# A change to a kernel

A Trainium2 kernel in raw Bass. Each change is traced through the code before it is run; then its result is given, and at the end why.

## The inputs

From the reference program:

~~~python
kernel_name = 'mk_gps_d1_gnn_r8_9b73bc'
~~~

The reference program's inputs, by name, type and shape:

~~~text
x: float32 [1250, 512]
src: int32 [21250]
dst: int32 [21250]
L0_gnn_gate_W: float32 [512, 4]
L0_gnn_gate_b: float32 [4]
L0_gnn_Wl: float32 [4, 2, 512, 512]
L0_gnn_bl: float32 [4, 2, 512]
L0_gnn_Wr: float32 [4, 2, 512, 512]
L0_mix_w_qkv: float32 [512, 1536]
L0_mix_w_out: float32 [512, 512]
L0_mix_b_out: float32 [512]
L0_ffn_gate_w: float32 [16, 512]
L0_ffn_expert_bias: float32 [16]
L0_ffn_shared_gate_up: float32 [1024, 512]
L0_ffn_shared_down: float32 [512, 512]
L0_ffn_expert_gate_up: float32 [16, 1024, 512]
L0_ffn_expert_down: float32 [16, 512, 512]
~~~

## The kernel

This version passes the check below. Parts that the changes do not touch are left out, as marked.

~~~python
import math
from contextlib import ExitStack
import concourse.bass as bass
from concourse import mybir
from concourse.alu_op_type import AluOpType as ALU
F32, F32R, BF16 = mybir.dt.float32, mybir.dt.float32r, mybir.dt.bfloat16
I16, I32, U32 = mybir.dt.int16, mybir.dt.int32, mybir.dt.uint32
ACT = mybir.ActivationFunctionType
AX = mybir.AxisListType
P = 128
N, D, E = 1250, 512, 21250
NT = math.ceil(N / P)
NP = NT * P
LAST = N - (NT - 1) * P
KD = D // P
CHUNKS = [(0, 428), (428, 426), (854, 426)]
EPS = 1e-5
ET = math.ceil(E / P)
EFULL = E // P
ETAIL = E - EFULL * P
WIN = 32
NW = NP // WIN
VISITS = 6
LONG = 3 * NW
ETP = ET + VISITS
KEY = 1312
WC = NT * WIN
PAIR_AFTER_Q = {2 * p + 1: p for p in range(6)}
PAIR_AFTER_KV = {i: 6 + i for i in range(NT)}
PAIR_AFTER_O = {2 * q + 1: 16 + q for q in range(4)}
GE = 4
HP = 4
VW = 130
NE, TOPK, FF = 16, 3, 512
GU = 2 * FF
ROUTED = (TOPK * N + NE * P) // P
TILES = NT + ROUTED
ROW = 528
GCOL, SCOL, TCOL = D, D + 4, D + 8
WB = GU // P + D // P
RB = 4
PREP_BANKS = (4, 6, 7)
DUMP = N
def program(nc, x, src, dst, gate_w, gate_b, wl, bl, wr, w_qkv, w_out, b_out, ffn_gate, ffn_bias,
            sh_gu, sh_dn, ex_gu, ex_dn, out):
    ctx = ExitStack()
    base = (nc.sbuf_base + 63) // 64 * 64
    def at(name, shape, dtype, offset):
        return nc.alloc_sbuf_tensor_at(name, shape, dtype, offset=base + offset)
    size = {F32: 4, F32R: 4, BF16: 2, I16: 2, I32: 4, U32: 4}
    place = [0]
    def here(name, shape, dtype):
        n = size[dtype]
        for s in shape[1:]:
            n *= s
        t = at(name, shape, dtype, place[0])
        place[0] += (n + 31) // 32 * 32
        assert base + place[0] <= nc.sbuf_usable_end, (name, place[0])
        return t
    ident = here("ident", [P, P], F32)
    ones_row = here("ones_row", [1, P], F32)
# ... lines 62 to 67 left out
    b1 = here("b1", [P, GE * KD], F32)
    bounds_i = here("bounds_i", [1, 3 * NW + 1], I32)
    ones_r = here("ones_r", [P, 2], F32R)
    fill = here("fill", [P, ROW], F32)
    place[0] = X0 = (place[0] + 255) // 256 * 256
    X = here("X", [P, NT, D], F32)
    XN = here("XN", [P, NT, D], F32)
    XT = here("XT", [P, KD, NP], F32)
    AT = here("AT", [P, NT, NP], I16)
    R0 = place[0]
    XN_L = at("XN_L", [P, NT, D], F32R, X0 + NT * D * 4)
    K = here("K", [P, NT, D], F32)
    V = here("V", [P, NT, HP, VW], F32)
    QT = here("QT", [P, KD, NP], F32)
    W0 = place[0]
    WQKV = here("WQKV", [P, KD, 3 * D], F32)
    WO = at("WO", [P, KD, D], F32, W0)
    expo = [here(f"expo{i}", [P, 512], F32) for i in range(2)]
    KVB = here("KVB", [P, HP, P], F32)
    KSB = here("KSB", [P, HP, P], F32)
# ... lines 88 to 105 left out
    place[0] = R0
# ... lines 107 to 114 left out
    row_f = here("row_f", [1, 3 * NW], F32)
    row_d = here("row_d", [1, NW], F32)
    place[0] = R0
    GT = here("GT", [P, KD, NP], F32)
    XN_H = at("XN_H", [P, NT, D], F32R, place[0])
    HT = here("HT", [P, KD, NP], F32)
    place[0] += 512
    W4 = [here(f"W{n}", [P, KD, D], F32) for n in ("l1", "r1", "l2", "r2")]
    b2 = here("b2", [1, D], F32)
    t1 = [here(f"t1_{i}", [P, D], F32) for i in range(2)]
    GH = here("GH", [P, NT, D], F32R)
    GL = at("GL", [P, NT, D], F32R, X0 + NT * D * 4)
    conv = [here(f"conv{i}", [P, NT, P], F32R) for i in range(2)]
    conv_low = here("conv_low", [P, NT, P], F32R)
    place[0] = X0 + NT * D * 4
    GUW = [here(f"GUW{s}", [P, 2, KD, GU], F32R) for s in "HL"]
    DNW = [here(f"DNW{s}", [P, 2, KD, D], F32R) for s in "HL"]
    raw = here("raw", [P, WB, D], F32)
# ... lines 133 to 146 left out
    XR = here("XR", [P, NT, ROW], F32)
# ... lines 148 to 158 left out
    M = here("M", [P, NT + 1, NE], F32)
# ... lines 160 to 167 left out
    upper = here("upper", [P, P], F32)
    ones2 = here("ones2", [P, P], F32)
    B = [ctx.enter_context(nc.psum_tensor(f"B{i}", [P, 512], F32)) for i in range(8)]
    slots = nc.dram_tensor("slots", [(TILES + 1) * P, ROW], F32, kind="Internal").ap()
    def sem(name):
        return ctx.enter_context(nc.semaphore(name))
    ready = {n: sem(n) for n in (
# ... lines 175 to 178 left out
        "at_pe", "den_done", "at_done", "o_pe", "o_done", "mix_setup",
        "hot_ready", "lhot_ready", "long_pe", "long_done", "at_ready", "win_pe", "win_done",
        "xn_h", "xn_l", "conv_done", "conv_l", "ag_low_pe", "ag_pe", "ag_inv", "ag_scaled", "ag_tpe", "ag_done",
        "h_pe", "h_done", "g_pe", "g_h", "g_done", "e_pe", "e_scaled", "e_gated", "e_done", "e_chain",
        "f_var", "f_std", "f_xn", "f_tpe", "f_tdone", "f_lg", "f_aff", "f_sel", "f_rank", "f_slots",
        "fill_made", "f_consts", "f_filled", "f_small", "f_placed", "f_shared", "f_base", "fgt_pe", "fgt_done",
        "prep_pe", "prep_h", "prep_l", "xg_in", "xt_tpe", "xt_h", "xt_l", "gate_pe", "up_pe",
        "sig_done", "hid_done", "h_tpe", "ht_h", "ht_l", "dn_pe", "y_done", "y_added", "y_free", "meta_done",
        "t_chain", "xg_read", "f_nt", "waited",
    )}
    w_in = [sem(f"w_in{i}") for i in range(4)]
    raw_in = [sem(f"raw_in{i}") for i in range(WB // RB)]
    S = ready
    block = ctx.enter_context(nc.Block())
    def cols(n):
        return slice(n * P, (n + 1) * P)
    def wait_first(eng, name, value):
        eng.wait_ge(S[name], value)
        eng.sem_inc(S["waited"], 1)
    def bank4(b):
        return B[b][:, :].rearrange("p (k n) -> p k n", k=KD)
    def experts(eng, tile):
        eng.wait_ge(S["f_nt"], 1)
        with eng.Fori(0, NE) as e:
            n = eng.value_load(nt_i[0:1, bass.ds(e, 1)], min_val=1, max_val=NT)
            tile(e, True)
            with eng.If(n > 1):
                with eng.Fori(1, n):
                    tile(e, False)
        n = eng.value_load(nt_i[0:1, NE:NE + 1], min_val=1, max_val=NT)
        with eng.Fori(0, n):
            tile(None, False)
    @block.sync
    def _(sp):
# ... lines 213 to 225 left out
        per = 8
# ... lines 227 to 230 left out
        sp.wait_ge(S["k_pe"], NT)
        sp.wait_ge(S["v_pe"], NT)
        sp.dma_start(WO[:, :, :], w_out.rearrange("(k p) n -> p k n", p=P)).then_inc(S["wqkv_in"], 16)
        mats = [wl[:, 0], wr[:, 0], wl[:, 1], wr[:, 1]]
        sp.wait_ge(S["o_pe"], NT)
        with sp.Fori(0, GE) as e:
            for m, (freed, per) in enumerate((("h_pe", 12), ("h_pe", 12), ("g_pe", NT), ("e_pe", NT))):
                sp.wait_ge(S[freed], e * per + 1)
                sp.dma_start(W4[m][:, :, :], mats[m][bass.ds(e, 1)].rearrange("o (k p) n -> p (o k) n", p=P)).then_inc(w_in[m], 16)
            sp.dma_start(b2[:, :], bl[bass.ds(e, 1), 1, :]).then_inc(w_in[3], 16)
        sp.wait_ge(S["e_done"], GE * NT + 2)
        sp.wait_ge(S["conv_done"], (GE + 1) * NT + 2)
        for r in range(WB // RB):
            w = sh_gu[r * RB * P:(r + 1) * RB * P, :] if r < 2 else sh_dn
            sp.dma_start(raw[:, r * RB:(r + 1) * RB, :], w.rearrange("(q p) d -> p q d", p=P)).then_inc(raw_in[r], 16)
# ... lines 246 to 250 left out
        sp.wait_ge(S["f_consts"], 1)
        sp.dma_start(slots[0:NP, :].rearrange("(t p) c -> p t c", p=P), XR[:, :, :]).then_inc(S["f_shared"], 16)
        def raw_blocks(e, r):
            w = ex_gu[bass.ds(e, 1), r * RB * P:(r + 1) * RB * P, :] if r < 2 else ex_dn[bass.ds(e, 1)]
            sp.dma_start(raw[:, r * RB:(r + 1) * RB, :], w.rearrange("o (q p) d -> p (o q) d", p=P)).then_inc(raw_in[r], 16)
# ... lines 256 to 262 left out
        def next_rows():
            g = sp.snap(tile_no, min_val=0, max_val=TILES - 1)
            sp.wait_ge(S["xt_tpe"], g + 1)
            sp.wait_ge(S["xg_read"], g + 1)
            sp.dma_start(xg[:, :], slots[bass.ds(g * P + P, P), :]).then_inc(S["xg_in"], 16)
            sp.reg_add(tile_no, tile_no, 1)
        sp.wait_ge(S["f_nt"], 1)
# ... lines 270 to 291 left out
    def _(pool):
        done = [0]
        def link(ins):
            done[0] += 1
            ins.then_inc(S["pool_chain"], 1)
            pool.wait_ge(S["pool_chain"], done[0])
# ... lines 298 to 301 left out
        link(pool.memset(e_raw[:, :, 1, :], 8191))
        pool.sem_inc(S["edge_fill"], 1)
        link(pool.memset(ones_r[:, :].bitcast(F32), 1.0))
        link(pool.memset(ident[:, :], 0.0))
        link(pool.affine_select(out=ident[:, :], in_=ident[:, :], compare_op=ALU.not_equal, fill=1.0,
                                base=0, pattern=[[-1, P]], channel_multiplier=1))
        link(pool.memset(valid[:, :], 1.0))
        link(pool.affine_select(out=valid[:, :], in_=valid[:, :], compare_op=ALU.is_ge, fill=0.0,
                                base=N - 1, pattern=[[-P, NT]], channel_multiplier=-1))
# ... lines 311 to 323 left out
        for e in range(GE):
            pool.dma_start(b1_rows[e * KD:(e + 1) * KD, :],
                           bl[e, 0].rearrange("(k p) -> k p", p=P)).then_inc(S["small_in"], 16)
        pool.dma_start(gw[:, :, :], gate_w.rearrange("(k p) n -> p k n", p=P)).then_inc(S["small_in"], 16)
        pool.dma_start(gb[:, :], gate_b.partition_broadcast(P)).then_inc(S["small_in"], 16)
# ... lines 329 to 340 left out
        for i in range(NT):
            pool.wait_ge(S["xn_h"], i + 1)
            pool.tensor_tensor(XN_L[:, i, :], XN[:, i, :], XN_H[:, i, :].bitcast(F32), ALU.subtract).then_inc(S["xn_l"], 1)
        pool.sem_inc(S["e_done"], 2)
        with pool.Fori(0, GE) as e:
            for i in range(NT):
                pool.wait_ge(S["e_gated"], e * NT + i + 3)
                pool.tensor_tensor(X[:, i, :], X[:, i, :], t1[i % 2][:, :], ALU.add).then_inc(S["e_done"], 1)
        pool.wait_ge(S["e_done"], GE * NT + 2)
        pool.wait_ge(S["conv_done"], (GE + 1) * NT + 2)
        link(pool.memset(XR[:, :, D:ROW], 0.0))
        pool.memset(XR[:, :, GCOL + TOPK:GCOL + TOPK + 1], 1.0)
        pool.iota(XR[:, :, SCOL + TOPK], pattern=[[P, NT]], base=0, channel_multiplier=1, **imprecise)
# ... lines 354 to 359 left out
        link(pool.affine_select(out=upper[:, :], in_=upper[:, :], compare_op=ALU.is_gt, fill=0.0,
                                base=0, pattern=[[1, P]], channel_multiplier=-1))
# ... lines 362 to 371 left out
        pool.reg_mov(tile_no, 0)
        def tile(scatter=None):
            g = pool.snap(tile_no, min_val=0, max_val=TILES - 1)
            if scatter is not None:
                r = P if scatter < NT - 1 else LAST
                for k in range(TOPK):
                    pool.indirect_dma_start(
                        out=slots, out_offset=bass.IndirectOffsetOnAxis(ap=sl_u[0:r, k, scatter:scatter + 1], axis=0),
                        in_=XR[0:r, scatter, :], in_offset=None).then_inc(S["f_placed"], 16)
            add_rows(g)
            pool.reg_add(tile_no, tile_no, 1)
        def add_rows(g):
            wait_first(pool, "y_done", g + 2)
            pool.indirect_dma_start(
                out=out, out_offset=bass.IndirectOffsetOnAxis(ap=y_tok[:, 0:1], axis=0),
                in_=y[:, :], in_offset=None, compute_op=ALU.add).then_inc(S["y_added"], 16)
            pool.wait_ge(S["y_added"], g * 16 + 16)
            pool.sem_inc(S["y_free"], 1)
# ... lines 390 to 397 left out
        add_rows(pool.snap(tile_no, min_val=NT + NE, max_val=TILES))
    @block.scalar
    def _(act):
# ... lines 401 to 409 left out
        def window_pair(p):
            for w in (2 * p, 2 * p + 1):
                act.wait_ge(S["win_pe"], w + 1)
                act.activation(AT[:, :, w * WIN:(w + 1) * WIN],
                               B[6 + w % 2][:, 0:WC].rearrange("p (a w) -> p a w", a=NT), ACT.Copy).then_inc(S["win_done"], 1)
# ... lines 415 to 422 left out
        for i in range(NT):
# ... lines 424 to 430 left out
            act.activation(V[:, i, :, 0:P], B[4 + i % 2][:, :].rearrange("p (h m) -> p h m", h=HP),
                           ACT.Copy).then_inc(S["v_done"], 1)
            window_pair(PAIR_AFTER_KV[i])
        act.wait_ge(S["kv_pe"], HP)
        for n in range(12):
# ... lines 436 to 439 left out
            else:
                act.wait_ge(S["at_done"], n - 1)
            act.activation(expo[n % 2][:, 0:w], B[2 + n % 2][:, 0:w], ACT.Copy, bias=1e-6).then_inc(S["den_done"], 1)
            if n < NT:
                act.activation(XN_H[:, n, :], XN[:, n, :], ACT.Copy).then_inc(S["xn_h"], 1)
        for i in sorted(PAIR_AFTER_O):
            window_pair(PAIR_AFTER_O[i])
        act.wait_ge(S["at_ready"], 1)
        for i in range(2):
            act.activation(conv[i][:, :, :], AT[:, :, cols(i)], ACT.Copy).then_inc(S["conv_done"], 1)
        for i in range(NT):
            act.wait_ge(S["ag_inv"], i + 1)
            if i >= 2:
                act.wait_ge(S["ag_tpe"], i - 1)
            act.activation(t1[i % 2][:, :], B[4 + i % 2][:, :], ACT.Copy, scale=inv_nat[:, i:i + 1]).then_inc(S["ag_scaled"], 1)
            act.activation(conv[i % 2][:, :, :], AT[:, :, cols((i + 2) % NT)], ACT.Copy).then_inc(S["conv_done"], 1)
        act.wait_ge(S["ag_tpe"], NT)
        act.sem_inc(S["h_done"], 2)
        act.wait_ge(S["small_in"], 16 * (GE + 3))
        with act.Fori(0, GE) as e:
            for n in range(12):
                (c, w), j = CHUNKS[n // KD], n % KD
                wait_first(act, "h_pe", e * 12 + n + 2)
                act.activation(HT[:, j, c:c + w], B[n % 2][:, 0:w], ACT.Relu,
                               bias=b1[:, bass.ds(e * KD + j, 1)]).then_inc(S["h_done"], 1)
            for i in range(NT):
                act.wait_ge(S["g_pe"], e * NT + i + 2)
                act.activation(GH[:, i, :], B[2 + i % 2][:, :], ACT.Copy).then_inc(S["g_h"], 1)
            for i in range(NT):
                act.wait_ge(S["e_pe"], e * NT + i + 2)
                act.wait_ge(S["e_done"], e * NT + i + 1)
                act.activation(t1[i % 2][:, :], B[4 + i % 2][:, :], ACT.Copy,
                               scale=inv_nat[:, i:i + 1]).then_inc(S["e_scaled"], 1)
                act.activation(conv[i % 2][:, :, :], AT[:, :, cols((i + 2) % NT)], ACT.Copy).then_inc(S["conv_done"], 1)
        act.wait_ge(S["f_var"], 1)
        act.activation(rstd[:, 1, :], rstd[:, 0, :], ACT.Sqrt).then_inc(S["f_std"], 1)
        act.preload_act_table(ACT.Sigmoid)
        for q in range(WB):
            act.wait_ge(S["prep_pe"], q + 1)
            dest = GUW[0][:, 0, :, cols(q)] if q < GU // P else DNW[0][:, 0, :, cols(q - GU // P)]
            act.activation(dest, bank4(PREP_BANKS[q % 3]), ACT.Copy).then_inc(S["prep_h"], 1)
            if 1 <= q <= NT:
                act.wait_ge(S["f_tpe"], q)
                act.activation(xft[(q - 1) % 2][:, :, :], bank4((q - 1) % 2), ACT.Copy).then_inc(S["f_tdone"], 1)
        act.wait_ge(S["xt_tpe"], 1)
        act.activation(xt[0][:, :, :], bank4(2), ACT.Copy).then_inc(S["xt_h"], 1)
        act.wait_ge(S["f_lg"], NT)
        act.activation(aff[:, :, :], B[3][:, 0:NT * NE].rearrange("p (t e) -> p t e", e=NE),
                       ACT.Sigmoid).then_inc(S["f_aff"], 1)
        def xt_high(n):
            act.wait_ge(S["xt_tpe"], n)
            act.activation(xt[0][:, :, :], bank4(2), ACT.Copy).then_inc(S["xt_h"], 1)
        act.sem_inc(S["y_done"], 1)
        tile_no = act.alloc_register("act_tile")
        act.reg_mov(tile_no, 0)
        def rows(g):
            act.wait_ge(S["dn_pe"], g + 1)
            act.wait_ge(S["meta_done"], g + 2)
            act.wait_ge(S["y_free"], g + 1)
            act.activation(y[:, :], B[5][:, :], ACT.Copy, scale=y_gate[:, 0:1]).then_inc(S["y_done"], 1)
        def tile(e, first):
            g = act.snap(tile_no, min_val=0, max_val=TILES - 1)
            par = None if e is None else (e + 1) & 1
            def blocks(*qs):
                for q in qs if first else ():
                    wait_first(act, "prep_pe", e * WB + (WB + q + 1))
                    if q < GU // P:
                        dest = GUW[0][:, bass.ds(par, 1), :, cols(q)]
                    else:
                        dest = DNW[0][:, bass.ds(par, 1), :, cols(q - GU // P)]
                    act.activation(dest.rearrange("p o k n -> p (o k) n"), bank4(PREP_BANKS[q % 3]),
                                   ACT.Copy).then_inc(S["prep_h"], 1)
# ... lines 512 to 523 left out
        rows(act.snap(tile_no, min_val=NT + NE, max_val=TILES))
    @block.vector
    def _(dve):
        done = [0]
        def link(ins):
            done[0] += 1
            ins.then_inc(S["chain"], 1)
            dve.wait_ge(S["chain"], done[0])
# ... lines 532 to 564 left out
        T = B[2][:, :].rearrange("p (g k t) -> p g k t", g=2, k=2)
# ... lines 566 to 612 left out
        def feature(n, dest, e_tile, bank, exp_sem, done_sem):
            dve.wait_ge(S[exp_sem], n + 1)
            link(dve.tensor_scalar(e_tile, e_tile, 1.0, None, ALU.min))
            dve.scalar_tensor_tensor(dest, bank, 0.0, e_tile, op0=ALU.max, op1=ALU.add).then_inc(S[done_sem], 1)
        def one_hots(slot, v, tile_col, window):
            dve.tensor_scalar(low1[:, slot, v, :], iota_low[:, :], lowT[:, tile_col], None, ALU.is_equal)
            return dve.tensor_scalar(key1[:, slot, v, :], iota_key[:, :], keyT[:, tile_col],
                                     neg_win[:, window], ALU.subtract, ALU.is_equal)
        def hot_pair(p):
            for w in (2 * p, 2 * p + 1):
                lo = dve.value_load(bounds_i[0:1, w:w + 1], min_val=0, max_val=ET - 1)
                if w >= 2:
                    dve.wait_ge(S["win_pe"], w - 1)
                for v in range(VISITS):
                    one_hots(w % 2, v, bass.ds(lo + v, 1), slice(w, w + 1)).then_inc(S["hot_ready"], 1)
# ... lines 628 to 656 left out
        with dve.If(long > 0):
            more = dve.alloc_register("dve_more")
            dve.reg_mov(more, 1)
            with dve.Fori(0, NW) as w:
                at = dve.value_load(bounds_i[0:1, bass.ds(w + NW, 1)], min_val=VISITS, max_val=ETP - 1)
                end = dve.value_load(bounds_i[0:1, bass.ds(w + 2 * NW, 1)], min_val=VISITS, max_val=ETP - 1)
                with dve.If(end > at):
                    with dve.Fori(at, end) as t:
                        m = dve.snap(more, min_val=1, max_val=NW * ET)
                        one_hots(0, 0, bass.ds(t, 1), bass.ds(w, 1)).then_inc(S["lhot_ready"], 1)
                        dve.wait_ge(S["long_pe"], m)
                        part = AT[:, :, bass.ds(w * WIN, WIN)]
# ... lines 669 to 673 left out
        def low_counts(n, i):
            with dve.If(long > 0):
                dve.wait_ge(S["conv_done"], n + 1)
                dve.wait_ge(S["ag_low_pe"], n + 1)
                dve.tensor_tensor(conv_low[:, :, :], AT[:, :, cols(i)], conv[i % 2][:, :, :].bitcast(F32), ALU.subtract)\
                    .then_inc(S["conv_l"], 1)
        for i in range(NT):
            low_counts(i, i)
            dve.wait_ge(S["ag_pe"], i + 1)
            link(dve.tensor_scalar(inv_nat[:, i:i + 1], B[2 + i % 2][:, 0:1], 1.0, None, ALU.max))
            dve.reciprocal(inv_nat[:, i:i + 1], inv_nat[:, i:i + 1]).then_inc(S["ag_inv"], 1)
            if i >= 1:
                dve.wait_ge(S["ag_tpe"], i)
                dve.tensor_copy(GT[:, :, cols(i - 1)], bank4((i - 1) % 2)).then_inc(S["ag_done"], 1)
        dve.wait_ge(S["ag_tpe"], NT)
        dve.tensor_copy(GT[:, :, cols(NT - 1)], bank4((NT - 1) % 2)).then_inc(S["ag_done"], 1)
        dve.sem_inc(S["g_done"], 2)
        dve.sem_inc(S["e_gated"], 2)
        with dve.Fori(0, GE) as e:
            for i in range(NT):
                dve.wait_ge(S["g_h"], e * NT + i + 1)
                dve.tensor_tensor(GL[:, i, :], B[2 + i % 2][:, :], GH[:, i, :].bitcast(F32), ALU.subtract).then_inc(S["g_done"], 1)
            for i in range(NT):
                low_counts(e * NT + (i + NT), i)
                dve.wait_ge(S["e_scaled"], e * NT + i + 1)
                dve.tensor_tensor(t1[i % 2][:, :], t1[i % 2][:, :], B[6 + i % 2][:, :], ALU.add).then_inc(S["e_chain"], 1)
                dve.wait_ge(S["e_chain"], e * NT + i + 1)
                dve.tensor_scalar(t1[i % 2][:, :], t1[i % 2][:, :], 0.0,
                                  coef[:, i, bass.ds(e, 1)], ALU.max, ALU.mult).then_inc(S["e_gated"], 1)
        dve.wait_ge(S["e_done"], GE * NT + 2)
        normalise(XR, "f_var", "f_std", "f_xn")
        def low_part(dest_l, dest_h, bank, done_sem):
            return dve.tensor_tensor(dest_l, bank, dest_h.bitcast(F32), ALU.subtract).then_inc(S[done_sem], 1)
        dve.wait_ge(S["fgt_pe"], 1)
        dve.tensor_copy(fgT[:, :, :], B[2][:, 0:KD * NE].rearrange("p (k e) -> p k e", e=NE)).then_inc(S["fgt_done"], 1)
# ... lines 709 to 712 left out
        STEPS = 8
        def gates(n, c):
            def step(k, ins):
                ins.then_inc(S["t_chain"], 1)
                dve.wait_ge(S["t_chain"], c + k)
# ... lines 718 to 789 left out
            def blocks(*qs):
                for q in qs if first else ():
                    dve.wait_ge(S["prep_h"], e * WB + (WB + q + 1))
                    ws, qq = (GUW, q) if q < GU // P else (DNW, q - GU // P)
                    pair = [w[:, bass.ds(par, 1), :, cols(qq)].rearrange("p o k n -> p (o k) n") for w in ws]
                    low_part(pair[1], pair[0], bank4(PREP_BANKS[q % 3]), "prep_l")
# ... lines 796 to 818 left out
    def _(pe):
        def product(bank, pairs, start=True, stop=True):
            todo = []
            for a, b in pairs:
                if isinstance(a, tuple):
                    todo += [(a[0], b[0]), (a[0], b[1]), (a[1], b[0])]
                else:
                    todo.append((a, b))
            for n, (a, b) in enumerate(todo):
                last = pe.matmul(bank, a, b, start=start and n == 0, stop=stop and n == len(todo) - 1)
            return last
        pe.wait_ge(S["edge_keys"], 1)
        pe.wait_ge(S["consts"], 1)
        T = B[2][:, :].rearrange("p (g k t) -> p g k t", g=2, k=2)
# ... lines 833 to 857 left out
        def window_pair(p):
            for w in (2 * p, 2 * p + 1):
                lo_h, b = w % 2, B[6 + w % 2][:, 0:WC]
                if w >= 2:
                    pe.wait_ge(S["win_done"], w - 1)
                for v in range(VISITS):
                    pe.wait_ge(S["hot_ready"], w * VISITS + v + 1)
                    last = pe.matmul(b, low1[:, lo_h, v, :], key1[:, lo_h, v, :], start=v == 0, stop=v == VISITS - 1)
                last.then_inc(S["win_pe"], 1)
# ... lines 867 to 926 left out
        def aggregate(n, i, bank, high, low, ones=None):
            def products(counts, parts, a, stop):
                for part in parts:
                    last = pe.matmul(bank, counts[:, a, :], part[:, a, :], start=False if started else True,
                                     stop=stop and part is parts[-1], skip_group_check=True)
                    started.append(1)
                return last
            started = []
            pe.wait_ge(S["conv_done"], n + 1)
            for a in range(NT - 1):
                products(conv[i % 2], (high, low), a, False)
            with pe.If(long > 0):
                pe.wait_ge(S["conv_l"], n + 1)
                for a in range(NT):
                    last = products(conv_low, (high,), a, False)
                if ones is None:
                    last.then_inc(S["ag_low_pe"], 1)
            if ones is not None:
                for a in range(NT):
                    pe.matmul(ones, conv[i % 2][:, a, :], ones_r[:, :], start=a == 0, stop=False, skip_group_check=True)
                with pe.If(long > 0):
                    for a in range(NT):
                        last = pe.matmul(ones, conv_low[:, a, :], ones_r[:, :], start=False, stop=False,
                                         skip_group_check=True)
                    last.then_inc(S["ag_low_pe"], 1)
            return products(conv[i % 2], (high, low), NT - 1, True)
        def transpose_rows_out(i):
            pe.wait_ge(S["ag_scaled"], i + 1)
            if i >= 2:
                pe.wait_ge(S["ag_done"], i - 1)
            for k in range(KD):
                last = pe.transpose(B[i % 2][:, cols(k)], t1[i % 2][:, cols(k)], ident[:, :])
            last.then_inc(S["ag_tpe"], 1)
        pe.wait_ge(S["xn_l"], NT)
        pe.sem_inc(S["ag_low_pe"], 1)
        for i in range(NT):
            if i < 2:
                pe.wait_ge(S["o_done"], NT - 1 + i)
            else:
                pe.wait_ge(S["ag_scaled"], i - 1)
            aggregate(i, i, B[4 + i % 2][:, :], XN_H, XN_L, ones=B[2 + i % 2][:, 0:2]).then_inc(S["ag_pe"], 1)
            if i >= 1:
                transpose_rows_out(i - 1)
        transpose_rows_out(NT - 1)
        pe.wait_ge(S["ag_done"], NT)
        pe.sem_inc(S["h_pe"], 1)
        pe.sem_inc(S["g_pe"], 1)
        pe.sem_inc(S["e_pe"], 1)
        with pe.Fori(0, GE) as e:
            for m in range(2):
                pe.wait_ge(w_in[m], e * 16 + 16)
            for n in range(12):
                (c, w), j = CHUNKS[n // KD], n % KD
                pe.wait_ge(S["h_done"], e * 12 + n + 1)
                product(B[n % 2][:, 0:w], [(W4[0][:, k, cols(j)], GT[:, k, c:c + w]) for k in range(KD)]
                        + [(W4[1][:, k, cols(j)], XT[:, k, c:c + w]) for k in range(KD)]).then_inc(S["h_pe"], 1)
            pe.wait_ge(S["h_done"], e * 12 + 14)
            pe.wait_ge(w_in[2], e * 16 + 16)
            for i in range(NT):
                pe.wait_ge(S["g_done"], e * NT + i + 1)
                product(B[2 + i % 2][:, :], [(HT[:, k, cols(i)], W4[2][:, k, :]) for k in range(KD)])\
                    .then_inc(S["g_pe"], 1)
            pe.wait_ge(S["g_done"], e * NT + NT + 2)
            pe.wait_ge(w_in[3], e * 32 + 32)
            for i in range(NT):
                pe.wait_ge(S["e_gated"], e * NT + i + 1)
                product(B[6 + i % 2][:, :], [(HT[:, k, cols(i)], W4[3][:, k, :]) for k in range(KD)]
                        + [(ones_row[:, :], b2[:, :])])
                aggregate(e * NT + (i + NT), i, B[4 + i % 2][:, :], GH, GL).then_inc(S["e_pe"], 1)
        pe.wait_ge(S["e_gated"], GE * NT + 2)
        pe.wait_ge(S["f_small"], 32)
        for k in range(KD):
# ... lines 999 to 1002 left out
        def weight_block(q):
            for k in range(KD):
                last = pe.transpose(B[PREP_BANKS[q % 3]][:, cols(k)], raw[:, q, cols(k)], ident[:, :])
            last.then_inc(S["prep_pe"], 1)
        def logits(i):
            pe.wait_ge(S["f_tdone"], i + 1)
            product(B[3][:, i * NE:(i + 1) * NE], [(xft[i % 2][:, k, :], fgT[:, k, :]) for k in range(KD)])\
                .then_inc(S["f_lg"], 1)
# ... lines 1011 to 1022 left out
        def transpose_rows(n):
            pe.wait_ge(S["xg_in"], n * 16)
            for k in range(KD):
                last = pe.transpose(B[2][:, cols(k)], xg[:, cols(k)], ident[:, :])
            last.then_inc(S["xt_tpe"], 1)
# ... lines 1028 to 1036 left out
        def split_product(bank, rows, weights, after):
            for k in range(KD):
                for n, (a, b) in enumerate(((0, 0), (0, 1), (1, 0))):
                    last = pe.matmul(bank, rows[a][:, k, :], weights[b](k), start=k == 0 and n == 0,
                                     stop=k == KD - 1 and n == 2)
                if k < KD - 1:
                    after(k)
            return last
        def down(g, after=lambda k: None):
            pe.wait_ge(S["ht_l"], g + 1)
            pe.wait_ge(S["y_done"], g + 1)
            par = pe.snap(previous, min_val=0, max_val=1)
            split_product(B[5][:, :], ht, [lambda k, w=w: w[:, bass.ds(par, 1), k, :].rearrange("p o n -> p (o n)")
                                           for w in DNW], after).then_inc(S["dn_pe"], 1)
            after(KD - 1)
# ... lines 1052 to 1055 left out
            def block(q):
                if first:
                    if q % RB == 0:
                        pe.wait_ge(raw_in[q // RB], e * 16 + 32)
                    pe.wait_ge(S["prep_l"], e * WB + (WB + q - 2))
                    weight_block(q)
# ... lines 1062 to 1079 left out
        down(pe.snap(tile_no, min_val=NT + NE, max_val=TILES))
    ctx.close()
_INS = ["x", "src", "dst", "L0_gnn_gate_W", "L0_gnn_gate_b", "L0_gnn_Wl", "L0_gnn_bl", "L0_gnn_Wr",
        "L0_mix_w_qkv", "L0_mix_w_out", "L0_mix_b_out", "L0_ffn_gate_w", "L0_ffn_expert_bias",
        "L0_ffn_shared_gate_up", "L0_ffn_shared_down", "L0_ffn_expert_gate_up", "L0_ffn_expert_down"]
def kernel(**inputs):
# ... lines 1086 to 1090 left out
    for name in _INS:
        a = np.ascontiguousarray(inputs[name])
        arrays[f"in_{name}"] = a
        args.append(nc.dram_tensor(f"in_{name}", a.shape, mybir.dt.from_np(a.dtype), kind="ExternalInput").ap())
    args.append(nc.dram_tensor("out_rows", (N + P, D), F32, kind="ExternalOutput").ap())
# ... lines 1096 to 1099 left out
~~~

## The check

Each version is built for the chip and then run in the instruction-level simulator with its race detector on. The run must end, and the outputs must be finite and agree with the reference within bounds. A version can fail by a data race, a semaphore race, a deadlock, NaN or inf, wrong values, a read of memory that it has not written, or a refusal by the build. The simulator fills memory that was never written with NaN and refuses most reads of bytes that still belong to an earlier tile.

## Change 1, to the kernel above

~~~diff
--- before.py
+++ after.py
@@ -15,6 +15,11 @@
 KD = D // P
 CHUNKS = [(0, 428), (428, 426), (854, 426)]
 EPS = 1e-5
+CW = CHUNKS[0][1]
+STEPS1 = len(CHUNKS) * 2 * KD
+RING = 4
+GRING = 3
+SLAB = (("WH", D), ("WL", D), ("XH", CW), ("XL", CW))
 ET = math.ceil(E / P)
 EFULL = E // P
 ETAIL = E - EFULL * P
@@ -68,6 +73,7 @@
     b1 = here("b1", [P, GE * KD], F32)
     bounds_i = here("bounds_i", [1, 3 * NW + 1], I32)
     ones_r = here("ones_r", [P, 2], F32R)
+    ones_k = here("ones_k", [1, P], F32R)
     fill = here("fill", [P, ROW], F32)
     place[0] = X0 = (place[0] + 255) // 256 * 256
     X = here("X", [P, NT, D], F32)
@@ -115,17 +121,28 @@
     row_f = here("row_f", [1, 3 * NW], F32)
     row_d = here("row_d", [1, NW], F32)
     place[0] = R0
-    GT = here("GT", [P, KD, NP], F32)
     XN_H = at("XN_H", [P, NT, D], F32R, place[0])
     HT = here("HT", [P, KD, NP], F32)
-    place[0] += 512
-    W4 = [here(f"W{n}", [P, KD, D], F32) for n in ("l1", "r1", "l2", "r2")]
-    b2 = here("b2", [1, D], F32)
-    t1 = [here(f"t1_{i}", [P, D], F32) for i in range(2)]
     GH = here("GH", [P, NT, D], F32R)
     GL = at("GL", [P, NT, D], F32R, X0 + NT * D * 4)
+    W = at("W", [P, 2, 2, KD, D], F32, place[0])
+    WR = here("WR", [P, 2, 2, KD, D], F32R)
+    b2 = [here(f"b2{s}", [1, D], t) for s, t in (("", F32), ("H", F32R), ("L", F32R))]
+    t1 = [here(f"t1_{i}", [P, D], F32) for i in range(2)]
+    conv0 = place[0]
     conv = [here(f"conv{i}", [P, NT, P], F32R) for i in range(2)]
     conv_low = here("conv_low", [P, NT, P], F32R)
+    graw = [here(f"graw{i}", [P, CW], F32) for i in range(GRING)]
+    slabs0 = place[0]
+    place[0] = conv0
+    slabs = [None, None] + [[here(f"slab{s}{i}", [P, n], F32R) for s, n in SLAB] for i in (2, 3)]
+    assert place[0] <= slabs0 - GRING * CW * 4 and slabs0 + 2 * (2 * D + 2 * CW) * 4 <= nc.sbuf_usable_end - base
+    place[0] = slabs0
+    slabs[0:2] = [[here(f"slab{s}{i}", [P, n], F32R) for s, n in SLAB] for i in (0, 1)]
+    place[0] = slabs0
+    hs = [[here(f"hs{s}{i}", [P, KD, P], F32R) for s in "HL"] for i in range(2)]
+    place[0] = slabs0
+    g_out = [here(f"g_out{i}", [P, KD, P], F32) for i in range(2)]
     place[0] = X0 + NT * D * 4
     GUW = [here(f"GUW{s}", [P, 2, KD, GU], F32R) for s in "HL"]
     DNW = [here(f"DNW{s}", [P, 2, KD, D], F32R) for s in "HL"]
@@ -168,6 +185,7 @@
     upper = here("upper", [P, P], F32)
     ones2 = here("ones2", [P, P], F32)
     B = [ctx.enter_context(nc.psum_tensor(f"B{i}", [P, 512], F32)) for i in range(8)]
+    gt = nc.dram_tensor("gt", [KD, P, NP], F32, kind="Internal").ap()
     slots = nc.dram_tensor("slots", [(TILES + 1) * P, ROW], F32, kind="Internal").ap()
     def sem(name):
         return ctx.enter_context(nc.semaphore(name))
@@ -179,14 +197,14 @@
         "at_pe", "den_done", "at_done", "o_pe", "o_done", "mix_setup",
         "hot_ready", "lhot_ready", "long_pe", "long_done", "at_ready", "win_pe", "win_done",
         "xn_h", "xn_l", "conv_done", "conv_l", "ag_low_pe", "ag_pe", "ag_inv", "ag_scaled", "ag_tpe", "ag_done",
-        "h_pe", "h_done", "g_pe", "g_h", "g_done", "e_pe", "e_scaled", "e_gated", "e_done", "e_chain",
+        "w1_in", "wl2_in", "wr2_in", "b2_in", "b2_split", "gt_out", "g_in", "slab_h", "slab_l", "l1_pe", "w2_h", "w2_l",
+        "hs_h", "hs_l", "h_done", "g_pe", "g_h", "g_done", "e_pe", "e_scaled", "e_gated", "e_done", "e_chain",
         "f_var", "f_std", "f_xn", "f_tpe", "f_tdone", "f_lg", "f_aff", "f_sel", "f_rank", "f_slots",
         "fill_made", "f_consts", "f_filled", "f_small", "f_placed", "f_shared", "f_base", "fgt_pe", "fgt_done",
         "prep_pe", "prep_h", "prep_l", "xg_in", "xt_tpe", "xt_h", "xt_l", "gate_pe", "up_pe",
         "sig_done", "hid_done", "h_tpe", "ht_h", "ht_l", "dn_pe", "y_done", "y_added", "y_free", "meta_done",
         "t_chain", "xg_read", "f_nt", "waited",
     )}
-    w_in = [sem(f"w_in{i}") for i in range(4)]
     raw_in = [sem(f"raw_in{i}") for i in range(WB // RB)]
     S = ready
     block = ctx.enter_context(nc.Block())
@@ -195,6 +213,12 @@
     def wait_first(eng, name, value):
         eng.wait_ge(S[name], value)
         eng.sem_inc(S["waited"], 1)
+    def hs_free(e, u):
+        if u < 2:
+            return "l1_pe", e * STEPS1 + (RING + STEPS1)
+        if u < NT + 2:
+            return "g_pe", e * NT + (u + 1)
+        return "e_pe", e * NT + (u - NT)
     def bank4(b):
         return B[b][:, :].rearrange("p (k n) -> p k n", k=KD)
     def experts(eng, tile):
@@ -231,15 +255,40 @@
         sp.wait_ge(S["k_pe"], NT)
         sp.wait_ge(S["v_pe"], NT)
         sp.dma_start(WO[:, :, :], w_out.rearrange("(k p) n -> p k n", p=P)).then_inc(S["wqkv_in"], 16)
-        mats = [wl[:, 0], wr[:, 0], wl[:, 1], wr[:, 1]]
+        def first_weights(e, half):
+            for m, t in enumerate((wl, wr)):
+                sp.dma_start(W[:, bass.ds(half, 1), m].rearrange("p o k n -> p (o k) n"),
+                             t[bass.ds(e, 1), 0].rearrange("o (k p) n -> p (o k) n", p=P)).then_inc(S["w1_in"], 16)
+        def second_weights(t, e, half, name):
+            sp.dma_start(W[:, bass.ds(half, 1), 1].rearrange("p o k n -> p (o k) n"),
+                         t[bass.ds(e, 1), 1].rearrange("o (k p) n -> p (o k) n", p=P)).then_inc(S[name], 16)
         sp.wait_ge(S["o_pe"], NT)
-        with sp.Fori(0, GE) as e:
-            for m, (freed, per) in enumerate((("h_pe", 12), ("h_pe", 12), ("g_pe", NT), ("e_pe", NT))):
-                sp.wait_ge(S[freed], e * per + 1)
-                sp.dma_start(W4[m][:, :, :], mats[m][bass.ds(e, 1)].rearrange("o (k p) n -> p (o k) n", p=P)).then_inc(w_in[m], 16)
-            sp.dma_start(b2[:, :], bl[bass.ds(e, 1), 1, :]).then_inc(w_in[3], 16)
+        first_weights(0, 0)
+        for i in range(NT):
+            sp.wait_ge(S["ag_done"], i + 1)
+            sp.dma_start(gt[:, :, cols(i)].rearrange("k p n -> p k n"), g_out[i % 2][:, :, :]).then_inc(S["gt_out"], 16)
+        sp.wait_ge(S["gt_out"], 16 * NT)
+        def expert_loads(e, last):
+            half = e & 1
+            for n in range(KD * len(CHUNKS)):
+                (c, w), k = CHUNKS[n // KD], n % KD
+                if n == GRING:
+                    wait_first(sp, "e_pe", e * NT + 1)
+                    second_weights(wl, e, (e + 1) & 1, "wl2_in")
+                    sp.dma_start(b2[0][:, :], bl[bass.ds(e, 1), 1, :]).then_inc(S["b2_in"], 16)
+                before = (n - GRING) // KD * 2 * KD + (n - GRING) % KD
+                wait_first(sp, "slab_l", e * STEPS1 + (STEPS1 + before + 1))
+                sp.dma_start(graw[n % GRING][:, 0:w], gt[k, :, c:c + w]).then_inc(S["g_in"], 16)
+            wait_first(sp, "slab_l", e * STEPS1 + 2 * STEPS1)
+            second_weights(wr, e, half, "wr2_in")
+            if not last:
+                wait_first(sp, "g_pe", e * NT + (NT + 2))
+                first_weights(e + 1, (e + 1) & 1)
+        with sp.Fori(0, GE - 1) as e:
+            expert_loads(e, False)
+        expert_loads(GE - 1, True)
         sp.wait_ge(S["e_done"], GE * NT + 2)
-        sp.wait_ge(S["conv_done"], (GE + 1) * NT + 2)
+        sp.wait_ge(S["conv_done"], (GE + 1) * NT)
         for r in range(WB // RB):
             w = sh_gu[r * RB * P:(r + 1) * RB * P, :] if r < 2 else sh_dn
             sp.dma_start(raw[:, r * RB:(r + 1) * RB, :], w.rearrange("(q p) d -> p q d", p=P)).then_inc(raw_in[r], 16)
@@ -302,6 +351,7 @@
         link(pool.memset(e_raw[:, :, 1, :], 8191))
         pool.sem_inc(S["edge_fill"], 1)
         link(pool.memset(ones_r[:, :].bitcast(F32), 1.0))
+        link(pool.memset(ones_k[:, :].bitcast(F32), 1.0))
         link(pool.memset(ident[:, :], 0.0))
         link(pool.affine_select(out=ident[:, :], in_=ident[:, :], compare_op=ALU.not_equal, fill=1.0,
                                 base=0, pattern=[[-1, P]], channel_multiplier=1))
@@ -347,7 +397,7 @@
                 pool.wait_ge(S["e_gated"], e * NT + i + 3)
                 pool.tensor_tensor(X[:, i, :], X[:, i, :], t1[i % 2][:, :], ALU.add).then_inc(S["e_done"], 1)
         pool.wait_ge(S["e_done"], GE * NT + 2)
-        pool.wait_ge(S["conv_done"], (GE + 1) * NT + 2)
+        pool.wait_ge(S["conv_done"], (GE + 1) * NT)
         link(pool.memset(XR[:, :, D:ROW], 0.0))
         pool.memset(XR[:, :, GCOL + TOPK:GCOL + TOPK + 1], 1.0)
         pool.iota(XR[:, :, SCOL + TOPK], pattern=[[P, NT]], base=0, channel_multiplier=1, **imprecise)
@@ -452,25 +502,67 @@
             if i >= 2:
                 act.wait_ge(S["ag_tpe"], i - 1)
             act.activation(t1[i % 2][:, :], B[4 + i % 2][:, :], ACT.Copy, scale=inv_nat[:, i:i + 1]).then_inc(S["ag_scaled"], 1)
-            act.activation(conv[i % 2][:, :, :], AT[:, :, cols((i + 2) % NT)], ACT.Copy).then_inc(S["conv_done"], 1)
+            if i + 2 < NT:
+                act.activation(conv[i % 2][:, :, :], AT[:, :, cols(i + 2)], ACT.Copy).then_inc(S["conv_done"], 1)
         act.wait_ge(S["ag_tpe"], NT)
-        act.sem_inc(S["h_done"], 2)
+        act.wait_ge(S["gt_out"], 16 * NT)
         act.wait_ge(S["small_in"], 16 * (GE + 3))
+        def h_tile(e, u):
+            wait_first(act, *hs_free(e, u))
+            act.activation(hs[u % 2][0][:, :, :], HT[:, :, cols(u % NT)], ACT.Copy).then_inc(S["hs_h"], 1)
         with act.Fori(0, GE) as e:
-            for n in range(12):
-                (c, w), j = CHUNKS[n // KD], n % KD
-                wait_first(act, "h_pe", e * 12 + n + 2)
-                act.activation(HT[:, j, c:c + w], B[n % 2][:, 0:w], ACT.Relu,
-                               bias=b1[:, bass.ds(e * KD + j, 1)]).then_inc(S["h_done"], 1)
+            half = act.snap(e & 1, min_val=0, max_val=1)
+            other = act.snap((e + 1) & 1, min_val=0, max_val=1)
+            def relu(c):
+                wait_first(act, "l1_pe", e * STEPS1 + (RING + (c + 1) * 2 * KD))
+                at0, w = CHUNKS[c]
+                for j in range(KD):
+                    act.activation(HT[:, j, at0:at0 + w], B[4 * (c % 2) + j][:, 0:w], ACT.Relu,
+                                   bias=b1[:, bass.ds(e * KD + j, 1)]).then_inc(S["h_done"], 1)
+            act.wait_ge(S["w1_in"], e * 32 + 32)
+            act.wait_ge(S["e_pe"], e * NT + 1)
+            for n in range(STEPS1):
+                (c, w), k = CHUNKS[n // (2 * KD)], n % (2 * KD)
+                wh, _, xh, _ = slabs[n % RING]
+                wait_first(act, "l1_pe", e * STEPS1 + (n + 1))
+                act.activation(wh[:, :], W[:, bass.ds(half, 1), k // KD, k % KD, :].rearrange("p o n -> p (o n)"), ACT.Copy)
+                if k < KD:
+                    g = n // (2 * KD) * KD + k
+                    act.wait_ge(S["g_in"], e * (16 * KD * 3) + 16 * (g + 1))
+                    source = graw[g % GRING][:, 0:w]
+                else:
+                    source = XT[:, k - KD, c:c + w]
+                act.activation(xh[:, 0:w], source, ACT.Copy).then_inc(S["slab_h"], 1)
+                if n // (2 * KD) > 0 and k == 2:
+                    relu(n // (2 * KD) - 1)
+                if n == STEPS1 // 2 + KD:
+                    wait_first(act, "wl2_in", e * 16 + 16)
+                    act.activation(WR[:, bass.ds(other, 1), 0].rearrange("p o k n -> p (o k) n"),
+                                   W[:, bass.ds(other, 1), 1].rearrange("p o k n -> p (o k) n"), ACT.Copy).then_inc(S["w2_h"], 1)
+                    act.wait_ge(S["b2_in"], e * 16 + 16)
+                    act.activation(b2[1][:, :], b2[0][:, :], ACT.Copy).then_inc(S["w2_h"], 1)
+            relu(2)
+            act.wait_ge(S["h_done"], e * 12 + 12)
+            h_tile(e, 0)
             for i in range(NT):
-                act.wait_ge(S["g_pe"], e * NT + i + 2)
-                act.activation(GH[:, i, :], B[2 + i % 2][:, :], ACT.Copy).then_inc(S["g_h"], 1)
+                h_tile(e, i + 1)
+                act.wait_ge(S["g_pe"], e * NT + (i + 3))
+                act.activation(GH[:, i, :], B[4 + i % 2][:, :], ACT.Copy).then_inc(S["g_h"], 1)
+                if i < 2:
+                    act.activation(conv[i][:, :, :], AT[:, :, cols(i)], ACT.Copy).then_inc(S["conv_done"], 1)
+                if i == 4:
+                    wait_first(act, "wr2_in", e * 16 + 16)
+                    act.activation(WR[:, bass.ds(half, 1), 0].rearrange("p o k n -> p (o k) n"),
+                                   W[:, bass.ds(half, 1), 1].rearrange("p o k n -> p (o k) n"), ACT.Copy).then_inc(S["w2_h"], 1)
             for i in range(NT):
+                if i + 1 < NT:
+                    h_tile(e, NT + i + 1)
                 act.wait_ge(S["e_pe"], e * NT + i + 2)
                 act.wait_ge(S["e_done"], e * NT + i + 1)
-                act.activation(t1[i % 2][:, :], B[4 + i % 2][:, :], ACT.Copy,
+                act.activation(t1[i % 2][:, :], B[2 + i % 2][:, :], ACT.Copy,
                                scale=inv_nat[:, i:i + 1]).then_inc(S["e_scaled"], 1)
-                act.activation(conv[i % 2][:, :, :], AT[:, :, cols((i + 2) % NT)], ACT.Copy).then_inc(S["conv_done"], 1)
+                if i + 2 < NT:
+                    act.activation(conv[i % 2][:, :, :], AT[:, :, cols(i + 2)], ACT.Copy).then_inc(S["conv_done"], 1)
         act.wait_ge(S["f_var"], 1)
         act.activation(rstd[:, 1, :], rstd[:, 0, :], ACT.Sqrt).then_inc(S["f_std"], 1)
         act.preload_act_table(ACT.Sigmoid)
@@ -677,23 +769,55 @@
                 dve.wait_ge(S["ag_low_pe"], n + 1)
                 dve.tensor_tensor(conv_low[:, :, :], AT[:, :, cols(i)], conv[i % 2][:, :, :].bitcast(F32), ALU.subtract)\
                     .then_inc(S["conv_l"], 1)
+        def rows_out(i):
+            dve.wait_ge(S["ag_tpe"], i + 1)
+            if i >= 2:
+                dve.wait_ge(S["gt_out"], 16 * (i - 1))
+            dve.tensor_copy(g_out[i % 2][:, :, :], bank4(i % 2)).then_inc(S["ag_done"], 1)
         for i in range(NT):
             low_counts(i, i)
             dve.wait_ge(S["ag_pe"], i + 1)
             link(dve.tensor_scalar(inv_nat[:, i:i + 1], B[2 + i % 2][:, 0:1], 1.0, None, ALU.max))
             dve.reciprocal(inv_nat[:, i:i + 1], inv_nat[:, i:i + 1]).then_inc(S["ag_inv"], 1)
             if i >= 1:
-                dve.wait_ge(S["ag_tpe"], i)
-                dve.tensor_copy(GT[:, :, cols(i - 1)], bank4((i - 1) % 2)).then_inc(S["ag_done"], 1)
-        dve.wait_ge(S["ag_tpe"], NT)
-        dve.tensor_copy(GT[:, :, cols(NT - 1)], bank4((NT - 1) % 2)).then_inc(S["ag_done"], 1)
+                rows_out(i - 1)
+        rows_out(NT - 1)
         dve.sem_inc(S["g_done"], 2)
         dve.sem_inc(S["e_gated"], 2)
+        dve.sem_inc(S["slab_l"], STEPS1)
+        def rest(dest, source, high):
+            return dve.tensor_tensor(dest, source, high.bitcast(F32), ALU.subtract)
+        def second_rest(half, n):
+            dve.wait_ge(S["w2_h"], n)
+            place = [t[:, bass.ds(half, 1), m].rearrange("p o k n -> p (o k) n") for t, m in ((WR, 1), (W, 1), (WR, 0))]
+            rest(*place).then_inc(S["w2_l"], 1)
+        def h_tile(e, u):
+            dve.wait_ge(S["hs_h"], e * (2 * NT) + (u + 1))
+            rest(hs[u % 2][1][:, :, :], HT[:, :, cols(u % NT)], hs[u % 2][0][:, :, :]).then_inc(S["hs_l"], 1)
         with dve.Fori(0, GE) as e:
+            half = dve.snap(e & 1, min_val=0, max_val=1)
+            other = dve.snap((e + 1) & 1, min_val=0, max_val=1)
+            for n in range(STEPS1):
+                (c, w), k = CHUNKS[n // (2 * KD)], n % (2 * KD)
+                wh, wlo, xh, xlo = slabs[n % RING]
+                dve.wait_ge(S["slab_h"], e * STEPS1 + (n + 1))
+                rest(wlo[:, :], W[:, bass.ds(half, 1), k // KD, k % KD, :].rearrange("p o n -> p (o n)"), wh[:, :])
+                source = graw[(n // (2 * KD) * KD + k) % GRING][:, 0:w] if k < KD else XT[:, k - KD, c:c + w]
+                rest(xlo[:, 0:w], source, xh[:, 0:w]).then_inc(S["slab_l"], 1)
+                if n == STEPS1 // 2 + KD:
+                    second_rest(other, e * 3 + 1)
+                    dve.wait_ge(S["w2_h"], e * 3 + 2)
+                    rest(b2[2][:, :], b2[0][:, :], b2[1][:, :]).then_inc(S["w2_l"], 1)
+            h_tile(e, 0)
             for i in range(NT):
+                h_tile(e, i + 1)
                 dve.wait_ge(S["g_h"], e * NT + i + 1)
-                dve.tensor_tensor(GL[:, i, :], B[2 + i % 2][:, :], GH[:, i, :].bitcast(F32), ALU.subtract).then_inc(S["g_done"], 1)
+                rest(GL[:, i, :], B[4 + i % 2][:, :], GH[:, i, :]).then_inc(S["g_done"], 1)
+                if i == 4:
+                    second_rest(half, e * 3 + 3)
             for i in range(NT):
+                if i + 1 < NT:
+                    h_tile(e, NT + i + 1)
                 low_counts(e * NT + (i + NT), i)
                 dve.wait_ge(S["e_scaled"], e * NT + i + 1)
                 dve.tensor_tensor(t1[i % 2][:, :], t1[i % 2][:, :], B[6 + i % 2][:, :], ALU.add).then_inc(S["e_chain"], 1)
@@ -968,31 +1092,49 @@
             if i >= 1:
                 transpose_rows_out(i - 1)
         transpose_rows_out(NT - 1)
+        def parts(a, b):
+            return (a[0], b[0]), (a[0], b[1]), (a[1], b[0])
         pe.wait_ge(S["ag_done"], NT)
-        pe.sem_inc(S["h_pe"], 1)
-        pe.sem_inc(S["g_pe"], 1)
+        pe.sem_inc(S["l1_pe"], RING)
+        pe.sem_inc(S["g_pe"], 2)
         pe.sem_inc(S["e_pe"], 1)
         with pe.Fori(0, GE) as e:
-            for m in range(2):
-                pe.wait_ge(w_in[m], e * 16 + 16)
-            for n in range(12):
-                (c, w), j = CHUNKS[n // KD], n % KD
-                pe.wait_ge(S["h_done"], e * 12 + n + 1)
-                product(B[n % 2][:, 0:w], [(W4[0][:, k, cols(j)], GT[:, k, c:c + w]) for k in range(KD)]
-                        + [(W4[1][:, k, cols(j)], XT[:, k, c:c + w]) for k in range(KD)]).then_inc(S["h_pe"], 1)
-            pe.wait_ge(S["h_done"], e * 12 + 14)
-            pe.wait_ge(w_in[2], e * 16 + 16)
+            half = pe.snap(e & 1, min_val=0, max_val=1)
+            other = pe.snap((e + 1) & 1, min_val=0, max_val=1)
+            pe.wait_ge(S["e_gated"], e * NT + 2)
+            for n in range(STEPS1):
+                chunk, k = n // (2 * KD), n % (2 * KD)
+                c, w = CHUNKS[chunk]
+                whi, wlo, xhi, xlo = slabs[n % RING]
+                if chunk == 2 and k == 0:
+                    pe.wait_ge(S["h_done"], e * 12 + 4)
+                pe.wait_ge(S["slab_l"], e * STEPS1 + (STEPS1 + n + 1))
+                for j in range(KD):
+                    for m, (a, b) in enumerate(parts((whi[:, cols(j)], wlo[:, cols(j)]), (xhi[:, 0:w], xlo[:, 0:w]))):
+                        last = pe.matmul(B[4 * (chunk % 2) + j][:, 0:w], a, b, start=k == 0 and m == 0,
+                                         stop=k == 2 * KD - 1 and m == 2)
+                last.then_inc(S["l1_pe"], 1)
+            def with_weights(bank, u, which, stop):
+                pe.wait_ge(S["hs_l"], e * (2 * NT) + (u + 1))
+                for k in range(KD):
+                    rows = [t[:, k, :] for t in hs[u % 2]]
+                    weights = [WR[:, bass.ds(which, 1), m, k, :].rearrange("p o n -> p (o n)") for m in range(2)]
+                    for m, (a, b) in enumerate(parts(rows, weights)):
+                        last = pe.matmul(bank, a, b, start=k == 0 and m == 0, stop=stop and k == KD - 1 and m == 2)
+                return last
+            pe.wait_ge(S["h_done"], e * 12 + 8)
+            pe.wait_ge(S["w2_l"], e * 3 + 1)
             for i in range(NT):
                 pe.wait_ge(S["g_done"], e * NT + i + 1)
-                product(B[2 + i % 2][:, :], [(HT[:, k, cols(i)], W4[2][:, k, :]) for k in range(KD)])\
-                    .then_inc(S["g_pe"], 1)
+                with_weights(B[4 + i % 2][:, :], i, other, True).then_inc(S["g_pe"], 1)
             pe.wait_ge(S["g_done"], e * NT + NT + 2)
-            pe.wait_ge(w_in[3], e * 32 + 32)
+            pe.wait_ge(S["w2_l"], e * 3 + 3)
             for i in range(NT):
                 pe.wait_ge(S["e_gated"], e * NT + i + 1)
-                product(B[6 + i % 2][:, :], [(HT[:, k, cols(i)], W4[3][:, k, :]) for k in range(KD)]
-                        + [(ones_row[:, :], b2[:, :])])
-                aggregate(e * NT + (i + NT), i, B[4 + i % 2][:, :], GH, GL).then_inc(S["e_pe"], 1)
+                with_weights(B[6 + i % 2][:, :], NT + i, half, False)
+                for m in range(2):
+                    pe.matmul(B[6 + i % 2][:, :], ones_k[:, :], b2[1 + m][:, :], start=False, stop=m == 1)
+                aggregate(e * NT + (i + NT), i, B[2 + i % 2][:, :], GH, GL).then_inc(S["e_pe"], 1)
         pe.wait_ge(S["e_gated"], GE * NT + 2)
         pe.wait_ge(S["f_small"], 32)
         for k in range(KD):
~~~

### Trace

1. Hunks, in order.
 - Constants: CW=428, STEPS1=24, RING=4, GRING=3, SLAB.
 - `ones_k` [1,P] F32R is added and memset on Pool.
 - Layout: `GT`, `W4` and the 512-byte pad go. `W`/`WR` share bytes; `b2` becomes three tiles; `graw`, `slabs`, `hs` and `g_out` arrive, with overlays.
 - DRAM `gt`; new semaphores `w1_in`, `wl2_in`, `wr2_in`, `b2_in`, `b2_split`, `gt_out`, `g_in`, `slab_h/l`, `l1_pe`, `w2_h/l`, `hs_h/l`; `w_in` and `h_pe` go; `hs_free` is added.
 - SP: weight loads, `gt` stores, `graw` loads. Pool and SP: `conv_done` target loses 2.
 - ACT: high parts, `relu`, `h_tile`, conv timing. DVE: low parts, `rows_out`. PE: split products, banks B0-B7.

2. Bytes after R0. HT 0-20480 (XN_H aliases it), GH to 40960, W/WR to 73728, b2 to 79872, t1 to 83968, conv to 94208, conv_low to 99328, graw (3 x 1728) to 104512. Slabs 2,3 take 2 x 7552 from 83968, ending 99072, inside conv_low. Slabs 0,1 end at 119616. The total needs X0, and part of the constants is left out, so it cannot be formed; the phase with GUW also grows by only the 512 bytes of `ones_k`.

3. Could an overlay destroy live data? XN_H now lies on K; it is written after `act.wait_ge(S["kv_pe"], HP)`. W half 0 (40960-57344) lies on QT, and its DMA follows `o_pe >= NT`. conv lies on expo, KVB and KSB; ACT reaches it after the last window pairs and `at_ready`. Slabs 2,3 lie on conv: at each expert start ACT waits `S["e_pe"], e * NT + 1`, so all earlier aggregates have ended. conv 0 and 1 are rewritten only after `h_tile(e, 0)` waits `l1_pe` at e*24+28, all 24 steps. hs on slabs 0,1 has that same wait. g_out on slabs 0,1 is covered by `gt_out >= 160` on ACT. These close.

4. Does conv_done add up? Prologue: 2 plus i=0..7 is 10; each expert 2 plus 8 is 10; total 50 = (GE+1)*NT. `aggregate(e*NT+(i+NT), ...)` waits n+1, for e=0, i=0: 11, the first expert conversion. Consistent.

5. Weight halves. e=0: first weights in half 0; wl layer 2 goes to W[1,1], the high part to WR[1,0], and the low part in place to WR[1,1]. After `slab_l` reaches 48, wr layer 2 goes to W[0,1]; `WR[half,0]` is overwritten after `wr2_in`. `first_weights(1, 1)` waits `g_pe` 12, which is 2+10, so wl is consumed. e=1 puts wl in half 0 after `e_pe` 11. `w2_h`/`w2_l` count 3 per expert, and PE waits 1 then 3. No reuse is unguarded.

6. PSUM. Chunks 0 and 2 use B0-B3, chunk 1 B4-B7. Chunk 2 waits `h_done` e*12+4, which is relu(0), issued at n=10 after `l1_pe` 4+8. G products use B4/B5 after `h_done` 8. E products use B6/B7 and B2/B3. The next expert waits `e_gated` e*NT+2, so DVE has read B6/B7 and ACT B2/B3. For G tile 2, `g_done` 3 means DVE finished with B4, and its `g_h` wait covers ACT. Banks close.

7. hs ring. u=2 waits `g_pe` 3: base 2 plus product 0. u=11 waits 12, all ten. u=12 waits `e_pe` 2: aggregate 0, after E product 0. The last, u=19, waits `e_pe` 9 at e=0: aggregate 7, after tile 17. Is there a cycle? At i=9 of the G loop `h_tile(e,10)` needs `g_pe` 11, nine products, all of whose tiles exist. At the E loop, i=1, PE already has tiles 10 and 11. No cycle.

8. Slab and load progress. slab n waits `l1_pe` n+1 over a base of 4, so step n-4 has ended. graw n=3 waits `slab_l` 24+1, consumption of load 0; n=7 waits 24+8+1, load 4 being step 8. ACT step 16 needs `wl2_in`, issued by SP before load 3. Nothing stalls.

9. Operands. `ones_k` is filled through a float32 bitcast before use; all moving widths are at most 512, and K=1 bias products pair F32R with F32R. `slab_l` is attached to the second DVE subtraction; ACT and DVE queues are strict FIFO, and the first result lands ahead of the second as in `one_hots`, which likewise increments on its second op.

10. DMA semaphores: can a wait be met by the wrong transfer? SP issues loads 0, 1 and 2 with only
`wait_first(sp, "slab_l", e * STEPS1 + (STEPS1 + before + 1))`. Python's floor gives before at n=0: -3//4*8+1 = -7; n=1: -6; n=2: -5. Targets at e=0 are 18, 19, 20, while DVE gives `slab_l` 24 at once. So all three go out with no wait on one another, each adding 16 to `g_in`. ACT step 0 waits `e * (16 * KD * 3) + 16 * (g + 1)`, that is 16, then reads graw[0].
The Trainium skill's DMA page states that each engine posts its own +1, that completion is not FIFO per issuing engine, and that two DMAs in flight on one semaphore let a wait pass early, asking for one semaphore per in-flight slot. Fifteen increments from load 0 and one from load 1 make 16 with graw[0] incomplete. Nothing between the loads excludes it. In the middle too: load 4 is issued once load 1 is consumed, while 2 and 3 may be in flight.

11. A second instance. DVE's `rows_out(2)` waits `gt_out >= 16` to reuse g_out[0]. Store 1 is issued on `ag_done` 2 without waiting for store 0, so its increments also count towards 16. By contrast `w1_in` waits for the sum of its pair, and `wl2_in`, `wr2_in` and `b2_in` have one transfer outstanding. The replaced `w_in` and the retained `raw_in` have a semaphore per slot.

12. Weighing: layout, banks, counts and progress hold on the printed lines. `gt_out`, met first, and `g_in` each let several outstanding DMAs satisfy an intermediate threshold, on every schedule that overlaps the transfers. In a FIFO model values would still be right, so the expected report is a semaphore race, with the resulting data race second. The remaining doubt is whether the detector treats transfers of one SP queue as ordered.

Verdict before the run: it fails with a semaphore race (chance of passing: 27 in 100).

### Result

The version failed with a semaphore race.

~~~text
SemaphoreRace: DVE (I-5434) waits for semaphore $158 gt_out >= 16, which can be met by SP (I-216) (incremented it to 16) and also by SP (I-218) (incremented it to 32): on hardware the wait may pass after either.
~~~

## Trying a fix

Step 11 found it: I-5434 is the wait of `rows_out(2)`, SP I-216 and I-218 are stores 0 and 1. Step 10 shows `g_in` likewise. Each ring slot needs its own semaphore, so that its next transfer is issued only after the wait for the previous one has passed.

~~~diff
--- before.py
+++ after.py
@@ -198,5 +198,5 @@
         "hot_ready", "lhot_ready", "long_pe", "long_done", "at_ready", "win_pe", "win_done",
         "xn_h", "xn_l", "conv_done", "conv_l", "ag_low_pe", "ag_pe", "ag_inv", "ag_scaled", "ag_tpe", "ag_done",
-        "w1_in", "wl2_in", "wr2_in", "b2_in", "b2_split", "gt_out", "g_in", "slab_h", "slab_l", "l1_pe", "w2_h", "w2_l",
+        "w1_in", "wl2_in", "wr2_in", "b2_in", "b2_split", "slab_h", "slab_l", "l1_pe", "w2_h", "w2_l",
         "hs_h", "hs_l", "h_done", "g_pe", "g_h", "g_done", "e_pe", "e_scaled", "e_gated", "e_done", "e_chain",
         "f_var", "f_std", "f_xn", "f_tpe", "f_tdone", "f_lg", "f_aff", "f_sel", "f_rank", "f_slots",
@@ -207,4 +207,6 @@
     )}
     raw_in = [sem(f"raw_in{i}") for i in range(WB // RB)]
+    gt_out = [sem(f"gt_out{i}") for i in range(2)]
+    g_in = [sem(f"g_in{i}") for i in range(GRING)]
     S = ready
     block = ctx.enter_context(nc.Block())
@@ -267,6 +269,7 @@
         for i in range(NT):
             sp.wait_ge(S["ag_done"], i + 1)
-            sp.dma_start(gt[:, :, cols(i)].rearrange("k p n -> p k n"), g_out[i % 2][:, :, :]).then_inc(S["gt_out"], 16)
-        sp.wait_ge(S["gt_out"], 16 * NT)
+            sp.dma_start(gt[:, :, cols(i)].rearrange("k p n -> p k n"), g_out[i % 2][:, :, :]).then_inc(gt_out[i % 2], 16)
+        for s in gt_out:
+            sp.wait_ge(s, 16 * (NT // 2))
         def expert_loads(e, last):
             half = e & 1
@@ -279,5 +282,5 @@
                 before = (n - GRING) // KD * 2 * KD + (n - GRING) % KD
                 wait_first(sp, "slab_l", e * STEPS1 + (STEPS1 + before + 1))
-                sp.dma_start(graw[n % GRING][:, 0:w], gt[k, :, c:c + w]).then_inc(S["g_in"], 16)
+                sp.dma_start(graw[n % GRING][:, 0:w], gt[k, :, c:c + w]).then_inc(g_in[n % GRING], 16)
             wait_first(sp, "slab_l", e * STEPS1 + 2 * STEPS1)
             second_weights(wr, e, half, "wr2_in")
@@ -506,5 +509,6 @@
                 act.activation(conv[i % 2][:, :, :], AT[:, :, cols(i + 2)], ACT.Copy).then_inc(S["conv_done"], 1)
         act.wait_ge(S["ag_tpe"], NT)
-        act.wait_ge(S["gt_out"], 16 * NT)
+        for s in gt_out:
+            act.wait_ge(s, 16 * (NT // 2))
         act.wait_ge(S["small_in"], 16 * (GE + 3))
         def h_tile(e, u):
@@ -529,5 +533,5 @@
                 if k < KD:
                     g = n // (2 * KD) * KD + k
-                    act.wait_ge(S["g_in"], e * (16 * KD * 3) + 16 * (g + 1))
+                    act.wait_ge(g_in[g % GRING], e * (16 * KD * len(CHUNKS) // GRING) + 16 * (g // GRING + 1))
                     source = graw[g % GRING][:, 0:w]
                 else:
@@ -773,5 +777,5 @@
             dve.wait_ge(S["ag_tpe"], i + 1)
             if i >= 2:
-                dve.wait_ge(S["gt_out"], 16 * (i - 1))
+                dve.wait_ge(gt_out[i % 2], 16 * (i // 2))
             dve.tensor_copy(g_out[i % 2][:, :, :], bank4(i % 2)).then_inc(S["ag_done"], 1)
         for i in range(NT):
~~~

Store i+2 follows `ag_done` i+3, hence the DVE wait for store i; load n+3 follows the `slab_l` count that comes after ACT's wait for load n. Final counts are 80 per store slot and 64 per load slot and expert, across expert boundaries too. Three more semaphores are needed, which probably fit. The larger doubt is a data race of the new overlays with tensors on left-out lines, which the first report may have hidden. Chance of passing: 77 in 100.

The patched version passed the check.

The run confirms the split of both semaphores together; neither `gt_out` nor `g_in` was run alone, and the patched version was not run on a chip. The patch cures the fault without adding order between the slots: each store and each load still follows the same `ag_done` or `slab_l` count. The try's "so that its next transfer is issued only after the wait" credits the semaphores with an order that `ag_done` and `slab_l` already gave. The forecast's doubt about overlays rested on left-out lines, and no such fault showed.

## Why change 1 failed

Between DMA increments on one semaphore, one that a wait did not count is harmless only if it is ordered after the wait or after the increments counted; here a neighbouring slot's transfer is ordered after neither. Before the change, DVE copied into SBUF `GT` and PE read it there, with no transfers to count. By the Trainium skill's DMA page a chip could be harmed too: DVE may overwrite the tile before it has been stored, leaving wrong values in `gt`.

The trace in hindsight. Step 11 found the reported pair; step 10 gave the rule. Four details are false or incomplete. Step 3, "W half 0 (40960-57344) lies on QT": K and V end at 20480 + 20800 = 41280, so its first 320 bytes lie on V. Step 3, "conv lies on expo, KVB and KSB": WQKV ends at 61760 + 24576 = 86336, so conv's first 2368 bytes, from 83968, lie on WQKV. Step 3, "g_out on slabs 0,1": its two tiles take 4096 bytes from 104512, which lie within the 7552 bytes of slab 0 alone. Step 11 says the replaced `w_in` had "a semaphore per slot": `w_in[3]` served both `W4[3]` and `b2`, guarded by the full sum `e * 32 + 32`. The result settles step 12's doubt: the increments of two transfers on one SP queue are not taken as ordered by their issue. Step 10's `g_in` fault follows from the same rule but was not run alone; the patched version lacks it, with `g_in[n % GRING]`, whose next load waits for consumption of the last.

To carry over. When a change streams tiles through a ring by DMA, check whether a second transfer on the same semaphore is ordered neither after a wait for the first one's count nor after the first one's increments; if so, that wait does not show which transfer landed.
